# A change to a kernel

A Trainium2 kernel in raw Bass. Each change is traced through the code before it is run; then its result is given, and at the end why.

## The inputs

From the reference program:

~~~python
kernel_name = 'mk_perceiver_d2_seqx_r2_d7f2dc'
~~~

The reference program's inputs, by name, type and shape:

~~~text
x: float32 [1, 512, 512]
ctx_1024: float32 [1, 8192, 512]
mask_S2_ik0: int32 [8192]
L0_xattn_qkv_w: float32 [1536, 512]
L0_xattn_proj_w: float32 [512, 512]
L0_xattn_proj_b: float32 [512]
L0_attn_sin: float32 [2048, 32]
L0_attn_cos: float32 [2048, 32]
L0_attn_decay: float32 [16, 2, 1]
L0_attn_Wq: float32 [512, 512]
L0_attn_Wv: float32 [512, 512]
L0_attn_Wo: float32 [512, 512]
L0_attn_Wg: float32 [512, 512]
L0_attn_ln_g: float32 [512]
L0_attn_ln_b: float32 [512]
L0_ffn_w_gate: float32 [1536, 512]
L0_ffn_w_up: float32 [1536, 512]
L0_ffn_w_down: float32 [512, 1536]
L1_xattn_Wq: float32 [512, 512]
L1_xattn_Wkv: float32 [64, 512]
L1_xattn_Wc: float32 [512, 512]
L1_attn_W_in: float32 [2320, 512]
L1_attn_conv_w: float32 [1280, 4]
L1_attn_conv_b: float32 [1280]
L1_attn_dt_bias: float32 [16]
L1_attn_A_log: float32 [16]
L1_attn_D: float32 [16]
L1_attn_norm_w: float32 [1024]
L1_attn_W_out: float32 [512, 1024]
L1_ffn_w1: float32 [2048, 512]
L1_ffn_conv_w: float32 [2048, 1, 3]
L1_ffn_conv_b: float32 [2048]
L1_ffn_w2: float32 [512, 2048]
~~~

## The kernel

This version passes the check below. Parts that the changes do not touch are left out, as marked.

~~~python
from contextlib import ExitStack
import concourse.bass as bass
from concourse import mybir
F32 = mybir.dt.float32
F16 = mybir.dt.float16
BF16 = mybir.dt.bfloat16
I32 = mybir.dt.int32
U32 = mybir.dt.uint32
ALU = mybir.AluOpType
ACT = mybir.ActivationFunctionType
AX = mybir.AxisListType
RMAX = bass.bass_isa.ReduceOp.max
RADD = bass.bass_isa.ReduceOp.add
P = 128
D = 512
DT = D // P
N = 512
NT = N // P
M = 8192
MT = M // P
CH = 4
NCH = MT // CH
PAIRS = NCH // 2
EPS = 1e-5
ROUND = 12582912.0
FF0 = 1536
F0T = FF0 // P
QB = 32
ATT_H = 16
DH = D // ATT_H
SSM_H = 16
SSM_P = 64
SSM_I = SSM_H * SSM_P
SSM_N = 128
CONV = SSM_I + 2 * SSM_N
CVT = CONV // P
IT = SSM_I // P
PROJ = 2 * SSM_I + 2 * SSM_N + SSM_H
FF1 = 2048
F1T = FF1 // P
QP = PROJ // 4
W_UP = 64.0
NEG = -1e30
Q_SCALE = float(D // 8) ** -0.5
def layout(v, np):
    def arr(name):
        return np.asarray(v[name])
    def blocks32(w):
        o, i = w.shape
        return w.reshape(o // QB, QB, i // P, P // QB, QB).transpose(3, 1, 2, 0, 4).reshape(P, (i // P) * o)
    def columns(x):
        return x.reshape(-1, P).T
# ... lines 53 to 56 left out
    out = {
# ... lines 58 to 70 left out
        "Wk1T": np.tile(wkv[:DH].T, (1, P // DH)), "Wv1T": np.tile(wkv[DH:].T, (1, P // DH)),
# ... lines 72 to 82 left out
def perceiver_kernel(nc, a, out, stages=6):
    ctx = ExitStack()
    with ctx:
        def sb(name, shape, dt):
            return ctx.enter_context(nc.sbuf_tensor(name, shape, dt))
        def sem(name):
            return ctx.enter_context(nc.semaphore(name))
        X = sb("X", [P, NT, D], F32)
        XN = sb("XN", [P, NT, D], F32)
        XT = sb("XT", [P, DT, N], F32)
        IDENT = sb("IDENT", [P, P], F32)
        ONES = sb("ONES", [P, P], F32)
        MEANW = sb("MEANW", [P, P], F32)
        UPPER = sb("UPPER", [P, P], F32)
        IDENTB = sb("IDENTB", [P, P], BF16)
        FUTUREB = sb("FUTUREB", [P, P], BF16)
        ZROW = sb("ZROW", [1, D], F16)
        MASKI = sb("MASKI", [P, MT], I32)
        MASK = sb("MASK", [P, MT], F32)
        W_RECIP = sb("W_RECIP", [P, 8], F32)
        W_MEAN = sb("W_MEAN", [P, 2], F32)
        MASKC = sb("MASKC", [P, 2, CH], F32)
        EPSC = sb("EPSC", [P, 1], F32)
        STATS = sb("STATS", [P, NT, 6], F32)
        MV = sb("MV", [P, NT, 2], F32)
        STD = sb("STD", [P, NT], F32)
        RSTD = sb("RSTD", [P, NT], F32)
        COLS = sb("COLS", [P, 64], F32)
        SM = sb("SM", [P, 64], F32)
        arena = sb("arena", [P, 178 * 256], F32)
        PS = ctx.enter_context(nc.psum_tensor("PS", [P, 8, 512], F32))
        def view(at, shape, dt=F32):
            size = 2 if dt in (F16, BF16) else 4
            n = 1
            for s in shape:
                n *= s
            v = arena[:, at // 4:(at + n * size) // 4]
            if dt != F32:
                v = v.bitcast(dt)
            if len(shape) == 1:
                return v
            if len(shape) == 2:
                return v.rearrange("p (a b) -> p a b", a=shape[0])
            return v.rearrange("p (a b c) -> p a b c", a=shape[0], b=shape[1])
        K = 1024
        def marks(*names):
            return {name: n + 1 for n, name in enumerate(names)}
        PE_MARK = marks("s0_close", "s0_den", "s1_mean", "s1_var", "s4_dt_psum", "s4_sums", "s5_row_psum", "s5_mag_psum", "s5_scale_psum")
        DVE_MARK = marks("s0_mask", "s1_rstd", "w_scale", "s3_memidx", "s4_dtb", "s4_dta", "s4_sums_read", "s5_xinv", "s5_row", "s5_scale",
                          "s5_out_scale")
        ACT_MARK = marks("s1_std", "s4_softplus", "s4_rms")
        POOL_MARK = marks("s0_primed", "const_ready", "s1_wall", "s3_primed", "s3_iota", "s4_pad", "s5_pad")
# ... lines 135 to 147 left out
        ln_rstd = sem("ln_rstd")
        ln_xn = sem("ln_xn")
        xt_psum = sem("xt_psum")
        xt_ready = sem("xt_ready")
        dve_order = sem("dve_order")
        settled = sem("settled")
        act_order = sem("act_order")
        pool_order = sem("pool_order")
        def settle(eng):
            eng.sem_inc(settled, 1)
        def norm_tile(dve, stage, t):
            n = NT * stage + t + 1
            dve.bn_stats(STATS[:, t, :], X[:, t, :]).then_inc(ln_stats, 1)
            dve.wait_ge(ln_stats, n)
            dve.bn_aggr(MV[:, t, :], STATS[:, t, :]).then_inc(ln_var, 1)
            dve.wait_ge(ln_std, n)
            dve.reciprocal(RSTD[:, t:t + 1], STD[:, t:t + 1]).then_inc(ln_rstd, 1)
            dve.wait_ge(ln_rstd, n)
            return dve.tensor_scalar(XN[:, t, :], X[:, t, :], MV[:, t, 0:1], RSTD[:, t:t + 1],
                                     ALU.subtract, ALU.mult)
        def norm_act(act, stage):
            for t in range(NT):
                act.wait_ge(ln_var, NT * stage + t + 1)
                act.activation(STD[:, t:t + 1], MV[:, t, 1:2], ACT.Sqrt, bias=EPSC[:, 0:1]).then_inc(ln_std, 1)
        def add_tile(dve, stage, t):
            dve.wait_ge(out_psum, NT * stage + t + 1)
            dve.tensor_tensor(X[:, t, :], PS[:, 4 + t, :], X[:, t, :], ALU.add).then_inc(x_done, 1)
            dve.wait_ge(x_done, NT * stage + t + 1)
        def turn_tile(pe, stage, t):
            pe.wait_ge(ln_xn, NT * stage + t + 1)
            for c in range(DT):
                ins = pe.transpose(PS[:, c, t * P:(t + 1) * P], XN[:, t, c * P:(c + 1) * P], IDENT[:, :])
                if t == NT - 1:
                    ins.then_inc(xt_psum, 1)
        def matmul_split(pe, out, weights, moving, c, n):
            (w_hi, w_lo), (m_hi, m_lo) = weights, moving
            pe.matmul(out, w_hi, m_hi, start=(c == 0), stop=False)
            pe.matmul(out, w_hi, m_lo, start=False, stop=False)
            return pe.matmul(out, w_lo, m_hi, start=False, stop=(c == n - 1))
        def transpose_x_act(act, stage):
            for c in range(DT):
                act.wait_ge(xt_psum, DT * stage + c + 1)
                act.copy(XT[:, c, :], PS[:, c, :]).then_inc(xt_ready, 1)
        class Order:
            def __init__(self, eng, s):
                self.eng, self.s, self.n = eng, s, 0
            def add(self, n):
                self.n += n
            def __call__(self, ins):
                self.n += 1
                ins.then_inc(self.s, 1)
                self.eng.wait_ge(self.s, self.n)
            def note(self, ins):
                self.n += 1
                ins.then_inc(self.s, 1)
            def wait(self):
                self.eng.wait_ge(self.s, self.n)
        ST = view(0, [MT, N])
        CR = view(128 * K, [2, CH, 512])
        CHI = view(144 * K, [2, CH, 512], F16)
        CLO = view(152 * K, [2, CH, 512], F16)
        QHI = view(160 * K, [DT, N], F16)
        QLO = view(164 * K, [DT, N], F16)
        PHI = view(160 * K, [CH, N], F16)
        PLO = view(172 * K, [CH, N], F16)
        PSUMS = view(164 * K, [N])
        RUNMAX = view(168 * K, [N])
        COLMAX = view(170 * K, [N])
        WQ = view(0, [DT, D])
        WK = view(8 * K, [DT, D])
        WQK = view(16 * K, [DT, D])
        PROJT = XN
        WVT = XT
        O = view(0, [NT, D])
        Z = view(8 * K, [DT, D])
        BIAS = view(16 * K, [D])
# ... lines 224 to 249 left out
        BANKS = 8
        AHEAD_SPLIT = 2
        AHEAD_TILES = CH + 1
        AHEAD_BANK = BANKS
# ... lines 254 to 480 left out
        RW = view(18 * K, [4, DT, D])
        STATE = view(50 * K, [DT, N])
        SQ = STATE
        Y = view(58 * K, [DT, N])
        GATE = view(66 * K, [DT, N])
        RSTDB = view(74 * K, [N])
        WABS = view(0, [2, 2048])
        LAM, LNG, LNB = SM[:, 0:DT], SM[:, DT:2 * DT], SM[:, 2 * DT:3 * DT]
# ... lines 489 to 496 left out
        def s1_loads(sp):
            for n, name in enumerate(("WvT", "WqT", "WgT", "WoT")):
                sp.dma_start(RW[:, n], a[name].rearrange("(t p) c -> p t c", p=P)).then_inc(w_in[1], 16)
            for dst, name in ((LAM, "lam"), (LNG, "lng"), (LNB, "lnb")):
                sp.dma_start(dst, a[name]).then_inc(w_in[1], 16)
        def s1_pool(pool, link):
            scale_pieces(pool, 0, 10)
            pool.wait_ge(s1_abs, 8)
            pool.partition_all_reduce(COLS[:, 56:64], COLS[:, 48:56], P, RADD).then_inc(pool_marks, 1)
        def s1_act(act, link):
            act.wait_ge(x_done, NT * 1)
            for r in range(2):
                act.dma_start(WABS[:, r, :], a["w12"][r]).then_inc(raw_in[r], 16)
            transpose_x_act(act, 1)
            for e in range(DT):
                for r in (2 * e, 2 * e + 1):
                    act.wait_ge(raw_in[r % 2], 16 * (r // 2 + 1))
                    act.activation(WABS[:, r % 2, :], WABS[:, r % 2, :], ACT.Abs,
                                   accum_out=COLS[:, 48 + r:49 + r]).then_inc(s1_abs, 1)
                add_round(act, 3 + e)
                if e < DT - 1:
                    for r in (2 * e + 2, 2 * e + 3):
                        act.wait_ge(s1_abs, r - 1)
                        act.dma_start(WABS[:, r % 2, :], a["w12"][r]).then_inc(raw_in[r % 2], 16)
                act.wait_ge(s1_proj, 3 * e + 3)
                act.activation(GATE[:, e, :], PS[:, (3 * e + 2) % 8, :], ACT.Silu).then_inc(s1_gate, 1)
            add_round(act, 7)
            for e in range(DT):
                act.wait_ge(s1_cent, e + 1)
                act.activation(SQ[:, e, :], Y[:, e, :], ACT.Square).then_inc(s1_sq, 1)
            act.wait_ge(pe_marks, PE_MARK["s1_var"])
            act.activation(RSTDB, PS[:, 5, :], ACT.Sqrt, bias=EPSC[:, 0:1]).then_inc(act_marks, 1)
            norm_act(act, 2)
        def s1_dve(dve, link):
# ... lines 531 to 543 left out
            for e in range(DT):
                dve.tensor_tensor(Y[:, e, :], Y[:, e, :], PS[:, 4, :], ALU.subtract).then_inc(s1_cent, 1)
            dve.wait_ge(act_marks, ACT_MARK["s1_std"])
            dve.reciprocal(RSTDB, RSTDB).then_inc(dve_marks, 1)
# ... lines 548 to 565 left out
        def s1_pe(pe):
            pe.wait_ge(w_in[1], 7 * 16)
            for e in range(DT):
                for n in range(3):
# ... lines 570 to 572 left out
                    for c in range(DT):
                        if g == 0:
                            pe.wait_ge(xt_ready, DT + c + 1)
                        ins = pe.matmul(PS[:, g % 8, :], RW[:, n, c, e * P:(e + 1) * P], XT[:, c, :],
                                        start=(c == 0), stop=(c == DT - 1))
# ... lines 578 to 593 left out
        UP = view(0, [F0T, N])
        GT = view(24 * K, [F0T, N])
        SG = view(48 * K, [F0T, N])
        PIECE = FF0
        PIECES = 3 * F0T * D // PIECE
        FRAW = view(76 * K, [4, PIECE])
        NBLK = PIECE // QB
        BSC = view(100 * K, [PIECES, NBLK])
        BRC = view(102 * K + 512, [PIECES, NBLK])
        FW = view(106 * K, [3, F0T * D])
        FWP = view(106 * K, [PIECES, PIECE])
        GTW = FW[:, 0].rearrange("p (t o) -> p t o", t=DT)
        UPW = FW[:, 1].rearrange("p (t o) -> p t o", t=DT)
        DNW = FW[:, 2].rearrange("p (t o) -> p t o", t=F0T)
        TILE_MAG = SM[:, 40:64].rearrange("p (a b) -> p a b", a=2)
        SLICES = 3
        PER = F0T // SLICES
        AM = COLS[:, 8:13]
        AR = COLS[:, 16:21]
        SC = COLS[:, 24:29]
        RC = COLS[:, 32:37]
        s2_raw = [sem(f"s2_raw{i}") for i in range(4)]
        s2_brc = sem("s2_brc")
        s2_scaled = sem("s2_scaled")
        s2_rounded = sem("s2_rounded")
        s2_w = sem("s2_w")
        s2_scale = sem("s2_scale")
        s2_mag = sem("s2_mag")
        s2_tmag = sem("s2_tmag")
        s2_all = sem("s2_all")
        s2_up_psum = sem("s2_up_psum")
        s2_up = sem("s2_up")
        s2_gt_psum = sem("s2_gt_psum")
        s2_gt = sem("s2_gt")
# ... lines 628 to 635 left out
        def s2_loads(sp):
            for p in range(PIECES):
                if p >= 4:
                    sp.wait_ge(s2_w, p - 3)
                sp.dma_start(FRAW[:, p % 4, :], a["ffnB"][p]).then_inc(s2_raw[p % 4], 16)
        def requantise(dve, link, p):
            if p < PIECES:
                dve.wait_ge(s2_raw[p % 4], 16 * (p // 4 + 1))
                w = FRAW[:, p % 4, :].rearrange("p (k s) -> p k s", s=QB)
                link(dve.tensor_reduce(BSC[:, p, :], w, AX.X, ALU.max, apply_absolute_value=True))
                link(dve.tensor_scalar(BSC[:, p, :], BSC[:, p, :], 1.0 / 7.0, 1e-12, ALU.mult, ALU.max))
                dve.reciprocal(BRC[:, p, :], BSC[:, p, :]).then_inc(s2_brc, 1)
            if p >= 2:
                p -= 2
                w = FRAW[:, p % 4, :].rearrange("p (k s) -> p k s", s=QB)
                dve.wait_ge(s2_rounded, p + 1)
                link(dve.scalar_tensor_tensor(out=w, in0=w, scalar=ROUND,
                                              in1=BSC[:, p, :].unsqueeze(2).to_broadcast([P, NBLK, QB]),
                                              op0=ALU.subtract, op1=ALU.mult))
                dve.transpose(FWP[:, p, :], FRAW[:, p % 4, :]).then_inc(s2_w, 1)
        def scale_pieces(pool, start, end):
            for p in range(start, end):
                w = FRAW[:, p % 4, :].rearrange("p (k s) -> p k s", s=QB)
                pool.wait_ge(s2_brc, p + 1)
                pool.tensor_tensor(w, w, BRC[:, p, :].unsqueeze(2).to_broadcast([P, NBLK, QB]),
                                   ALU.mult).then_inc(s2_scaled, 1)
        def add_round(act, p):
            act.wait_ge(s2_scaled, p + 1)
            act.activation(FRAW[:, p % 4, :], FRAW[:, p % 4, :], ACT.Copy, bias=ROUND).then_inc(s2_rounded, 1)
        def tiles(v, k):
            return v[:, k * PER:(k + 1) * PER, :]
        def s2_pool(pool, link):
            for n in range(4):
                if n == 1:
                    scale_pieces(pool, 10, PIECES)
                pool.wait_ge(s2_mag, n + 1)
                pool.partition_all_reduce(AR[:, n:n + 1], AM[:, n:n + 1], P, RMAX).then_inc(s2_all, 1)
            pool.wait_ge(s2_scale, 4)
            for k in range(SLICES):
                link(pool.tensor_scalar(tiles(UP, k), tiles(UP, k), RC[:, 3:4], ROUND, ALU.mult, ALU.add))
                pool.tensor_scalar(tiles(UP, k), tiles(UP, k), -ROUND, SC[:, 3:4], ALU.add, ALU.mult).then_inc(s2_up_q, 1)
            pool.wait_ge(s2_mag, 5)
            pool.partition_all_reduce(AR[:, 4:5], AM[:, 4:5], P, RMAX).then_inc(s2_all, 1)
        def take_up(act, start, end):
            for g in range(start, end):
                act.wait_ge(s2_up_psum, g + 1)
                act.copy(UP[:, g, :], PS[:, (F0T + g) % 8, :]).then_inc(s2_up, 1)
        def s2_act(act, link):
            transpose_x_act(act, 2)
            for g in range(F0T):
                act.wait_ge(s2_gt_psum, g + 1)
                act.copy(GT[:, g, :], PS[:, g % 8, :]).then_inc(s2_gt, 1)
                if g % 2 == 0 and g < 8:
                    add_round(act, 8 + g // 2)
            act.wait_ge(s2_scale, 2)
            for k in range(SLICES):
                act.activation(tiles(GT, k), tiles(GT, k), ACT.Copy, scale=RC[:, 1:2], bias=ROUND).then_inc(s2_gt_r, 1)
            take_up(act, 0, 3)
            for k in range(SLICES):
                act.wait_ge(s2_gt_q, k + 1)
                act.activation(tiles(SG, k), tiles(GT, k), ACT.Sigmoid).then_inc(s2_sg, 1)
                take_up(act, 3 + k, 4 + k)
            for k in range(SLICES):
                act.wait_ge(s2_sg, k + 1)
                act.activation(tiles(SG, k), tiles(SG, k), ACT.Copy, scale=65536.0, bias=ROUND).then_inc(s2_sg_r, 1)
                take_up(act, 6 + k, 7 + k)
            take_up(act, 9, F0T)
            act.wait_ge(s2_scale, 3)
            for k in range(SLICES):
                act.activation(tiles(GT, k), tiles(GT, k), ACT.Copy, scale=RC[:, 2:3], bias=ROUND).then_inc(s2_p_r, 1)
            act.wait_ge(s2_scale, 5)
            for k in range(SLICES):
                act.activation(tiles(GT, k), tiles(GT, k), ACT.Copy, scale=RC[:, 4:5], bias=ROUND).then_inc(s2_h_r, 1)
            norm_act(act, 3)
        def s2_dve(dve, link):
            def scale_of(n, last=None):
                dve.wait_ge(s2_all, n + 1)
                if last is not None:
                    link(dve.tensor_scalar(AR[:, n:n + 1], AR[:, n:n + 1], SC[:, last:last + 1], None, ALU.mult))
                link(dve.tensor_scalar(SC[:, n:n + 1], AR[:, n:n + 1], 1.0 / 32767.0, 1e-12, ALU.mult, ALU.max))
                if last is None:
                    dve.reciprocal(RC[:, n:n + 1], SC[:, n:n + 1]).then_inc(s2_scale, 1)
                else:
                    link(dve.reciprocal(RC[:, n:n + 1], SC[:, n:n + 1]))
                    dve.tensor_scalar(RC[:, n:n + 1], RC[:, n:n + 1], SC[:, last:last + 1], None,
                                      ALU.mult).then_inc(s2_scale, 1)
                dve.wait_ge(s2_scale, n + 1)
# ... lines 723 to 725 left out
            link(dve.tensor_scalar(XN[:, :, :], XN[:, :, :], RC[:, 0:1], ROUND, ALU.mult, ALU.add))
            for t in range(NT):
                dve.tensor_scalar(XN[:, t, :], XN[:, t, :], ROUND, SC[:, 0:1], ALU.subtract, ALU.mult).then_inc(ln_xn, 1)
            def tile_magnitude(n, v, g, copied):
                dve.wait_ge(copied, g + 1)
                dve.tensor_reduce(TILE_MAG[:, n, g:g + 1], v[:, g, :], AX.X, ALU.max,
                                  apply_absolute_value=True).then_inc(s2_tmag, 1)
            for g in range(F0T):
                tile_magnitude(0, GT, g, s2_gt)
                if g % 2 and g < 8:
                    requantise(dve, link, 10 + g // 2)
            dve.wait_ge(s2_tmag, NT + F0T)
            dve.tensor_reduce(AM[:, 1:2], TILE_MAG[:, 0, :], AX.X, ALU.max).then_inc(s2_mag, 1)
            scale_of(1)
# ... lines 740 to 745 left out
            for k in range(SLICES):
# ... lines 747 to 752 left out
                if k < 2:
                    for g in range(4 + 2 * k, 6 + 2 * k):
                        tile_magnitude(1, UP, g, s2_up)
            dve.wait_ge(s2_tmag, NT + F0T + 8 + SLICES)
            dve.tensor_reduce(AM[:, 2:3], TILE_MAG[:, 0, 0:SLICES], AX.X, ALU.max).then_inc(s2_mag, 1)
            scale_of(2)
            for g in range(8, F0T):
                tile_magnitude(1, UP, g, s2_up)
            dve.wait_ge(s2_tmag, NT + 2 * F0T + SLICES)
            dve.tensor_reduce(AM[:, 3:4], TILE_MAG[:, 1, :], AX.X, ALU.max).then_inc(s2_mag, 1)
            scale_of(3)
            for k in range(SLICES):
# ... lines 765 to 768 left out
                dve.tensor_reduce(TILE_MAG[:, 1, k:k + 1], tiles(GT, k), AX.XY, ALU.max,
                                  apply_absolute_value=True).then_inc(s2_tmag, 1)
            dve.wait_ge(s2_tmag, NT + 2 * F0T + 2 * SLICES)
            dve.tensor_reduce(AM[:, 4:5], TILE_MAG[:, 1, 0:SLICES], AX.X, ALU.max).then_inc(s2_mag, 1)
            scale_of(4, last=2)
# ... lines 774 to 780 left out
        def s2_pe(pe):
            for t in range(NT):
                turn_tile(pe, 2, t)
            for n, (w, psum) in enumerate(((GTW, s2_gt_psum), (UPW, s2_up_psum))):
                pe.wait_ge(s2_w, 4 * n + 4)
                for g in range(F0T):
                    at = n * F0T + g
                    if at >= 8:
                        if at - 8 < F0T:
                            pe.wait_ge(s2_gt, at - 7)
                        else:
                            pe.wait_ge(s2_up, at - 7 - F0T)
                    for c in range(DT):
                        if at == 0:
                            pe.wait_ge(xt_ready, DT * 2 + c + 1)
                        ins = pe.matmul(PS[:, at % 8, :], w[:, c, g * P:(g + 1) * P], XT[:, c, :],
                                        start=(c == 0), stop=(c == DT - 1))
                    ins.then_inc(psum, 1)
            pe.wait_ge(s2_w, PIECES)
            for g in range(F0T):
                pe.wait_ge(s2_hid, g // PER + 1)
                for t in range(NT):
                    ins = pe.matmul(PS[:, 4 + t, :], GT[:, g, t * P:(t + 1) * P], DNW[:, g, :],
                                    start=(g == 0), stop=(g == F0T - 1))
                    if g == F0T - 1:
                        ins.then_inc(out_psum, 1)
            for t in range(NT):
                turn_tile(pe, 3, t)
# ... lines 809 to 818 left out
        QS = view(146 * K, [DT, N])
        TRAW = view(154 * K, [2048])
        TMID = view(162 * K, [2048])
        TOP8 = view(170 * K, [2, NT, 8])
        IDX8 = view(171 * K, [2, NT, 8], U32)
        TOPV = view(172 * K, [NCH, NT])
        TOPI = view(172 * K + 512, [NCH, NT])
        FROM_END = view(173 * K, [NCH, NT], I32)
        FROM_ENDF = view(173 * K + 512, [NCH, NT])
        BEST = view(174 * K, [NT])
        MEMIDX = view(174 * K + 64, [NT], U32)
        NMAX = view(174 * K + 512, [NT * ATT_H])
        RS3 = view(175 * K, [NT * ATT_H])
        MEM = view(106 * K, [NT, D])
        MEMT = view(114 * K, [DT, N])
        MKT = view(122 * K, [N])
        MVAL = view(124 * K, [NT, DH])
        PB = view(126 * K, [6, N])
        ATTT = view(138 * K, [DT, N])
        PTB = view(154 * K, [2, NT, N])
        WINH = view(0, [4 * DT, QP], F16)
        WINL = view(18 * K + 512, [4 * DT, QP], F16)
        WINRAW = [XN[:, 2 * b:2 * b + 2, :].rearrange("p a b -> p (a b)")[:, 0:QP] for b in range(2)]
        UNITS = NT * ATT_H
        LAG = 4
# ... lines 844 to 875 left out
        def s3_sp(sp):
            sp.wait_ge(s2_w, PIECES)
            sp.dma_start(WQ1, a["Wq1T"].rearrange("(t p) c -> p t c", p=P)).then_inc(w_in[3], 16)
            sp.dma_start(WK1, a["Wk1T"].rearrange("(t p) c -> p t c", p=P)).then_inc(w_in[3], 16)
# ... lines 880 to 943 left out
            def turn(u):
                h, t = u // NT, u % NT
                act.wait_ge(s3_pt_psum, u + 1)
                if h >= 2:
                    act.wait_ge(s3_pv, h - 1)
                act.copy(PTB[:, h % 2, :, t * P:(t + 1) * P],
                         PS[:, 4 + u % 2, :].rearrange("p (m l) -> p m l", m=NT)).then_inc(s3_pt[1], 1)
# ... lines 951 to 1001 left out
            def turn(u):
                h, t = u // NT, u % NT
                dve.wait_ge(s3_pt_psum, u + 1)
                if h >= 2:
                    dve.wait_ge(s3_pv, h - 1)
                dve.tensor_copy(PTB[:, h % 2, :, t * P:(t + 1) * P],
                                PS[:, 4 + u % 2, :].rearrange("p (m l) -> p m l", m=NT)).then_inc(s3_pt[0], 1)
# ... lines 1009 to 1021 left out
        def s3_pe(pe):
            pe.wait_ge(w_in[3], 64)
            for e in range(DT):
                for c in range(DT):
                    if e == 0:
                        pe.wait_ge(xt_ready, DT * 3 + c + 1)
                    ins = pe.matmul(PS[:, 4 + e, :], WQ1[:, c, e * P:(e + 1) * P], XT[:, c, :],
                                    start=(c == 0), stop=(c == DT - 1))
# ... lines 1030 to 1063 left out
            def logits(u):
                h, t = u // NT, u % NT
                rows = slice(DH * (h % 4), DH * (h % 4) + DH)
                if u >= 4:
                    pe.wait_ge(s3_p, u - 3)
                pe.matmul(PS[:, u % 4, :], QS[rows, h // 4, t * P:(t + 1) * P], MKT[rows, :],
                          start=True, stop=True).then_inc(s3_logits, 1)
            def turn(u):
                pe.wait_ge(s3_pn, u + 1)
                if u >= 2:
                    pe.wait_ge(s3_pt[u % 2], u // 2)
                for m in range(NT):
                    ins = pe.transpose(PS[:, 4 + u % 2, m * P:(m + 1) * P], PB[:, u % 6, m * P:(m + 1) * P],
                                       IDENT[:, :])
                ins.then_inc(s3_pt_psum, 1)
            def weigh(h):
                pe.wait_ge(s3_pt[0], 2 * h + 2)
                pe.wait_ge(s3_pt[1], 2 * h + 2)
                if h >= 8:
                    pe.wait_ge(s3_attt, h // 4 - 1)
                for m in range(NT):
                    ins = pe.matmul(PS[DH * (h % 4):DH * (h % 4) + DH, 6 + (h // 4) % 2, :], MVAL[:, m, :],
                                    PTB[:, h % 2, m, :], start=(m == 0), stop=(m == NT - 1))
                ins.then_inc(s3_pv, 1)
# ... lines 1088 to 1102 left out
            turn_tile(pe, 4, NT - 1)
        WIN_HI = view(0, [DT, PROJ], F16)
        WIN_LO = view(18 * K + 512, [DT, PROJ], F16)
        XT_HI = XT[:, 0:2, :].rearrange("p a b -> p (a b)").bitcast(F16).rearrange("p (c n) -> p c n", c=DT)
        XT_LO = XT[:, 2:4, :].rearrange("p a b -> p (a b)").bitcast(F16).rearrange("p (c n) -> p c n", c=DT)
        WOUT = view(37 * K, [IT, D])
        XBC = view(85 * K, [CVT, N + 3])
        CV = view(106 * K, [CVT, N])
        ZG = view(127 * K, [NT, SSM_I])
        YS = view(143 * K, [NT, SSM_I])
        DTX = view(85 * K, [SSM_I + SSM_P])
        WDTX = view(90 * K, [SSM_I])
        DECAY = view(94 * K, [SSM_H, P])
        BNAT = view(163 * K, [P])
        HS = view(102 * K, [SSM_I])
        TMP = view(159 * K, [SSM_I])
        YT = view(106 * K, [IT, N])
        SMALL = 164 * K
        CONVW = view(SMALL, [CVT, 4])
        CONVB = view(SMALL + 256, [CVT])
        DTB = view(SMALL + 512, [SSM_H])
        ALOG = view(SMALL + 768, [SSM_H])
        SSMD = view(SMALL + 1024, [SSM_H])
        NORMW = view(SMALL + 1280, [IT])
        DTV = view(SMALL + 1536, [NT, SSM_H])
        DTA = view(SMALL + 1792, [NT, SSM_H])
        DTVA = view(SMALL + 1536, [2 * NT, SSM_H])
        SUMS = view(SMALL + 3584, [2, NT, SSM_H])
        DTE = view(SMALL + 2048, [NT, SSM_H])
        LA = view(SMALL + 2304, [3, SSM_H])
        ELA = view(SMALL + 2560, [3, SSM_H])
        NLA = view(SMALL + 2816, [SSM_H])
        MS = view(SMALL + 3072, [NT])
        RMS = view(SMALL + 3328, [NT])
        s4_xt_hi = sem("s4_xt_hi")
        s4_conv_psum = sem("s4_conv_psum")
        s4_conv_in = sem("s4_conv_in")
        s4_conv = sem("s4_conv")
# ... lines 1141 to 1153 left out
        s4_state = sem("s4_state")
        s4_hs = sem("s4_hs")
        s4_ys = sem("s4_ys")
        s4_ms = sem("s4_ms")
        s4_yn = sem("s4_yn")
        s4_yt_psum = sem("s4_yt_psum")
        s4_yt = sem("s4_yt")
        def heads(v, n=SSM_H):
            return v.rearrange("p (h c) -> p h c", h=n)
        def s4_loads(sp):
            sp.dma_start(WOUT, a["WoutT"].rearrange("(t p) c -> p t c", p=P)).then_inc(w_in[4], 16)
        def s4_sp(sp):
            sp.wait_ge(x_done, NT * 4)
            for dst, name in ((CONVW, "convw"), (CONVB, "convb"), (NORMW, "normw")):
                sp.dma_start(dst, a[name]).then_inc(small_in, 16)
            for dst, name in ((DTB, "dtb"), (ALOG, "alog"), (SSMD, "ssmd")):
                sp.dma_start(dst, a[name].partition_broadcast(P)).then_inc(small_in, 16)
        def s4_pool(pool, link):
            pool.wait_ge(x_done, NT * 4)
            pool.memset(XBC[:, :, 0:3], 0.0).then_inc(pool_marks, 1)
        def s4_act(act, link):
            for c in range(DT):
                act.wait_ge(xt_psum, DT * 4 + c + 1)
                act.copy(XT_HI[:, c, :], PS[:, c, :]).then_inc(s4_xt_hi, 1)
            act.wait_ge(dve_marks, DVE_MARK["s4_dtb"])
            link(act.activation(DTE, DTV, ACT.Abs))
            link(act.activation(DTE, DTE, ACT.Exp, scale=-1.0))
            act.wait_ge(small_in, 8 * 16)
            link(act.activation(ALOG, ALOG, ACT.Exp))
            act.activation(DTE, DTE, ACT.Ln, bias=1.0).then_inc(act_marks, 1)
            for g in range(CVT + 2):
                if g < CVT:
                    act.wait_ge(s4_conv_psum, g + 1)
                    act.activation(XBC[:, g, 3:], PS[:, g % 4, :], ACT.Copy, scale=1.0 / W_UP).then_inc(s4_conv_in, 1)
                if g >= 2:
                    act.wait_ge(s4_conv, g - 1)
                    act.activation(CV[:, g - 2, :], CV[:, g - 2, :], ACT.Silu).then_inc(s4_cv, 1)
            for g in range(2 * NT):
                act.wait_ge(s4_z_psum, g + 1)
                act.activation(ZG[:, g // 2, (g % 2) * 512:(g % 2 + 1) * 512], PS[:, 4 + g % 2, :],
                               ACT.Silu, scale=1.0 / W_UP).then_inc(s4_z, 1)
            for q in range(NT):
                act.wait_ge(s4_la, q + 1)
                act.activation(ELA, LA, ACT.Exp).then_inc(s4_ela, 1)
                if q:
                    act.wait_ge(s4_intra, q)
                for h in range(SSM_H):
                    act.wait_ge(s4_decay_psum, (SSM_H * q + h) // 4 + 1)
                    ins = act.activation(DECAY[:, h, :], PS[:, 4 + h // 4, (h % 4) * P:(h % 4 + 1) * P], ACT.Exp,
                                         bias=NLA[:, h:h + 1])
                    if h % 4 == 3:
                        ins.then_inc(s4_decay, 1)
            for q in range(NT):
                act.wait_ge(s4_ys, q + 1)
                act.activation(ZG[:, q, :], YS[:, q, :], ACT.Square, accum_out=MS[:, q:q + 1]).then_inc(s4_ms, 1)
                act.wait_ge(s4_ms, q + 1)
            act.activation(RMS, MS, ACT.Sqrt, scale=1.0 / SSM_I, bias=EPSC[:, 0:1]).then_inc(act_marks, 1)
            for c in range(IT):
                act.wait_ge(s4_yt_psum, c + 1)
                if c == 0:
                    act.wait_ge(small_in, 8 * 16)
                act.activation(YT[:, c, :], PS[:, c % 4, :], ACT.Copy, scale=NORMW[:, c:c + 1]).then_inc(s4_yt, 1)
            norm_act(act, 5)
        def s4_dve(dve, link):
            for c in range(DT):
                dve.wait_ge(s4_xt_hi, c + 1)
                dve.tensor_tensor(XT_LO[:, c, :], PS[:, c, :], XT_HI[:, c, :], ALU.subtract).then_inc(xt_ready, 1)
            dve.wait_ge(small_in, 8 * 16)
            dve.wait_ge(pe_marks, PE_MARK["s4_dt_psum"])
            dve.scalar_tensor_tensor(out=DTV, in0=PS[:, 6, :].rearrange("p (t c) -> p t c", t=NT)[:, :, P - SSM_H:],
# ... lines 1224 to 1248 left out
            for q in range(NT):
# ... lines 1250 to 1254 left out
                link(dve.tensor_scalar(NLA, LA[:, 0, :], -1.0, None, ALU.mult))
                dve.tensor_tensor(LA[:, 1, :], LA[:, 2, :], LA[:, 0, :], ALU.subtract).then_inc(s4_la, 1)
                link(dve.tensor_copy(BNAT, PS[:, 2, 0:P]))
                xs = PS[:, 0:2, :].rearrange("p a (h c) -> p (a h) c", c=SSM_P)
# ... lines 1259 to 1278 left out
                dve.wait_ge(s4_z, 2 * q + 2)
                dve.tensor_tensor(YS[:, q, :], YS[:, q, :], ZG[:, q, :], ALU.mult).then_inc(s4_ys, 1)
                dve.wait_ge(s4_hs, q + 1)
                link(dve.tensor_tensor(heads(HS), heads(HS), ELA[:, 2, :].unsqueeze(2).to_broadcast([P, SSM_H, SSM_P]),
# ... lines 1283 to 1287 left out
            for q in range(NT):
                dve.tensor_scalar(YS[:, q, :], YS[:, q, :], RMS[:, q:q + 1], None, ALU.mult).then_inc(s4_yn, 1)
            for t in range(NT):
                add_tile(dve, 4, t)
                quantise_row_tile(dve, link, t)
        def s4_pe(pe):
            pe.wait_ge(s3_win_lo, 4 * DT + 2)
            for t in range(NT):
                cols = slice(t * P, (t + 1) * P)
                for c in range(DT):
                    if t == 0:
                        pe.wait_ge(xt_ready, DT * 4 + c + 1)
                    ins = matmul_split(pe, PS[:, 6, cols], (XT_HI[:, c, cols], XT_LO[:, c, cols]),
                                       (WIN_HI[:, c, PROJ - P:PROJ], WIN_LO[:, c, PROJ - P:PROJ]), c, DT)
# ... lines 1302 to 1326 left out
            for q in range(NT):
# ... lines 1328 to 1333 left out
                pe.transpose(PS[:, 2, 0:P], CV[:, IT, cols], IDENT[:, :])
                pe.matmul(PS[:, 3, 0:P], CV[:, IT, cols], CV[:, IT + 1, cols], start=True, stop=True).then_inc(s4_small, 1)
                if q == 0:
                    pe.wait_ge(dve_marks, DVE_MARK["s4_sums_read"])
# ... lines 1338 to 1379 left out
        XQT = view(85 * K, [DT, N], BF16)
        HT = view(89 * K, [F1T, N + 2])
        CO = view(122 * K, [F1T, N])
        HQ = view(154 * K, [F1T, N], BF16)
        ROWSC = view(170 * K, [N])
        AMX = view(172 * K, [N])
        FCW = view(0, [F1T, 3])
        FCB = view(1 * K, [F1T])
        HABS = view(2 * K, [4, N])
        TAP1 = view(10 * K, [2, N])
        XCL = COLS[:, 0:4]
        XSC = COLS[:, 4:8]
        XINV = COLS[:, 8:12]
        HCL = COLS[:, 12:16]
        HSC = COLS[:, 16:20]
        OSC = COLS[:, 20:24]
        s5_h_psum = sem("s5_h_psum")
        s5_h = sem("s5_h")
        s5_tap0 = sem("s5_tap0")
        s5_tap1 = sem("s5_tap1")
        s5_tap = sem("s5_tap")
        s5_conv = sem("s5_conv")
        s5_silu = sem("s5_silu")
        s5_habs = sem("s5_habs")
        s5_mag = sem("s5_mag")
        s5_scaled = sem("s5_scaled")
        s5_rounded = sem("s5_rounded")
        s5_hq = sem("s5_hq")
        def s5_sp(sp):
            sp.wait_ge(x_done, NT * 5)
            sp.dma_start(FCW, a["fconvw"]).then_inc(w_in[5], 16)
            sp.dma_start(FCB, a["fconvb"]).then_inc(w_in[5], 16)
        def s5_pool(pool, link):
            pool.wait_ge(x_done, NT * 5)
            pool.memset(HT[:, :, 0:1], 0.0)
            pool.memset(HT[:, :, N + 1:N + 2], 0.0).then_inc(pool_marks, 1)
            for g in range(F1T):
                pool.wait_ge(s5_h, g + 1)
                if g >= 2:
                    pool.wait_ge(s5_tap, g - 1)
                pool.tensor_scalar(TAP1[:, g % 2, :], HT[:, g, 1:N + 1], FCW[:, g, 1:2], 1.0,
                                   ALU.mult, ALU.mult).then_inc(s5_tap1, 1)
                pool.wait_ge(s5_tap0, g + 1)
                pool.wait_ge(s5_tap1, g + 1)
                pool.tensor_tensor(CO[:, g, :], CO[:, g, :], TAP1[:, g % 2, :], ALU.add).then_inc(s5_tap, 1)
            for g in range(F1T):
                pool.wait_ge(s5_rounded, g + 1)
                pool.tensor_scalar(HQ[:, g, :], CO[:, g, :], 1.0, -ROUND, ALU.mult, ALU.add).then_inc(s5_hq, 1)
        def s5_act(act, link):
            for c in range(DT):
                act.wait_ge(xt_psum, DT * 5 + c + 1)
                act.copy(XQT[:, c, :], PS[:, c, :]).then_inc(xt_ready, 1)
            act.wait_ge(w_in[5], 32)
            act.wait_ge(pool_marks, POOL_MARK["s5_pad"])
            for g in range(F1T + 2):
# ... lines 1435 to 1438 left out
                if g >= 2:
                    d = g - 2
                    act.wait_ge(s5_conv, d + 1)
                    act.activation(CO[:, d, :], CO[:, d, :], ACT.Silu).then_inc(s5_silu, 1)
                    act.wait_ge(s5_silu, d + 1)
                    if d >= 4:
                        act.wait_ge(s5_mag, d - 2)
                    act.activation(HABS[:, d % 4, :], CO[:, d, :], ACT.Abs).then_inc(s5_habs, 1)
            for g in range(F1T):
                act.wait_ge(s5_scaled, g + 1)
                act.activation(CO[:, g, :], CO[:, g, :], ACT.Copy, bias=ROUND).then_inc(s5_rounded, 1)
        def quantise_row_tile(dve, link, t):
            link(norm_tile(dve, 5, t))
            link(dve.tensor_reduce(XCL[:, t:t + 1], XN[:, t, :], AX.X, ALU.max, apply_absolute_value=True))
            link(dve.tensor_scalar(XCL[:, t:t + 1], XCL[:, t:t + 1], 1e-5, None, ALU.max))
            link(dve.reciprocal(XSC[:, t:t + 1], XCL[:, t:t + 1]))
            link(dve.tensor_scalar(XSC[:, t:t + 1], XSC[:, t:t + 1], 127.0, None, ALU.mult))
            link(dve.tensor_scalar(XN[:, t, :], XN[:, t, :], XSC[:, t:t + 1], ROUND, ALU.mult, ALU.add))
            dve.tensor_scalar(XN[:, t, :], XN[:, t, :], ROUND, None, ALU.subtract).then_inc(ln_xn, 1)
        def s5_dve(dve, link):
            dve.tensor_scalar(XINV, XCL, 1.0 / 127.0, W_MEAN[:, 0:1], ALU.mult, ALU.mult).then_inc(dve_marks, 1)
# ... lines 1460 to 1464 left out
            for g in range(F1T + 4):
                if g < F1T:
                    dve.wait_ge(s5_h_psum, g + 1)
                    dve.tensor_tensor(HT[:, g, 1:N + 1], PS[:, g % 8, :], ROWSC, ALU.mult).then_inc(s5_h, 1)
                if 2 <= g < F1T + 2:
                    d = g - 2
                    dve.wait_ge(s5_tap, d + 1)
                    dve.scalar_tensor_tensor(out=CO[:, d, :], in0=HT[:, d, 2:N + 2], scalar=FCW[:, d, 2:3],
                                             in1=CO[:, d, :], op0=ALU.mult, op1=ALU.add).then_inc(s5_conv, 1)
                if g >= 4:
                    d = g - 4
# ... lines 1476 to 1481 left out
            link(dve.reciprocal(HSC, HCL))
            dve.tensor_scalar(HSC, HSC, 127.0, None, ALU.mult).then_inc(dve_marks, 1)
            dve.tensor_scalar(OSC, HCL, 1.0 / 127.0, W_MEAN[:, 1:2], ALU.mult, ALU.mult).then_inc(dve_marks, 1)
            dve.wait_ge(pe_marks, PE_MARK["s5_scale_psum"])
            for g in range(F1T):
                dve.tensor_tensor(CO[:, g, :], CO[:, g, :], PS[:, 6, :], ALU.mult).then_inc(s5_scaled, 1)
            dve.wait_ge(dve_marks, DVE_MARK["s5_out_scale"])
            for t in range(NT):
# ... lines 1490 to 1492 left out
        def s5_pe(pe):
# ... lines 1494 to 1500 left out
            for g in range(F1T):
                if g >= 8:
                    pe.wait_ge(s5_h, g - 7)
                for c in range(DT):
                    if g == 0:
                        pe.wait_ge(xt_ready, DT * 5 + c + 1)
                    ins = pe.matmul(PS[:, g % 8, :], W1B[:, c, g * P:(g + 1) * P], XQT[:, c, :],
                                    start=(c == 0), stop=(c == DT - 1))
# ... lines 1509 to 1525 left out
        SP_PARTS = [s0_sp, (lambda *a: None), (lambda *a: None), s3_sp, s4_sp, s5_sp]
        POOL_PARTS = [s0_pool, s1_pool, s2_pool, s3_pool, s4_pool, s5_pool]
        ACT_PARTS = [s0_act, s1_act, s2_act, s3_act, s4_act, s5_act]
        DVE_PARTS = [s0_dve, s1_dve, s2_dve, s3_dve, s4_dve, s5_dve]
        PE_PARTS = [s0_pe, s1_pe, s2_pe, s3_pe, s4_pe, s5_pe]
# ... lines 1531 to 1533 left out
        def _(sp):
            sp.dma_start(X[:, :, :], a["x"].rearrange("(t p) c -> p t c", p=P)).then_inc(x_in, 16)
            for part in SP_PARTS[:stages]:
                part(sp)
            sp.wait_ge(x_done, NT * stages)
            sp.dma_start(out.rearrange("(t p) c -> p t c", p=P), X[:, :, :]).then_inc(out_done, 16)
            sp.wait_ge(out_done, 16)
        @block.gpsimd
        def _(pool):
            link = Order(pool, pool_order)
            setup_pool(pool, link)
            for part in POOL_PARTS[:stages]:
                part(pool, link)
        @block.scalar
        def _(act):
            link = Order(act, act_order)
            act.wait_ge(pool_marks, POOL_MARK["const_ready"])
            for part in ACT_PARTS[:stages]:
                part(act, link)
        @block.vector
        def _(dve):
            link = Order(dve, dve_order)
            dve.wait_ge(x_in, 16)
            dve.wait_ge(pool_marks, POOL_MARK["const_ready"])
            for part in DVE_PARTS[:stages]:
                part(dve, link)
        @block.tensor
        def _(pe):
            pe.wait_ge(pool_marks, POOL_MARK["const_ready"])
            for part in PE_PARTS[:stages]:
                part(pe)
def kernel(**inputs):
# ... lines 1566 to 1571 left out
    for name, value in layout(inputs, np).items():
        value = np.ascontiguousarray(value)
        arrays[f"in_{name}"] = value
        aps[name] = nc.dram_tensor(f"in_{name}", value.shape, mb.dt.from_np(value.dtype), kind="ExternalInput").ap()
    out = nc.dram_tensor("out_latents", (N, D), F32, kind="ExternalOutput").ap()
# ... lines 1577 to 1580 left out
~~~

## The check

Each version is built for the chip and then run in the instruction-level simulator with its race detector on. The run must end, and the outputs must be finite and agree with the reference within bounds. A version can fail by a data race, a semaphore race, a deadlock, NaN or inf, wrong values, a read of memory that it has not written, or a refusal by the build. The simulator fills memory that was never written with NaN and refuses most reads of bytes that still belong to an earlier tile. The race detector takes semaphore waits and drains, with what follows from them, as order. Queue order serves between TensorE's matmuls and transposes, except in the row-tile case below; on another engine it does not order a compute instruction's write after an earlier compute instruction's read, whatever the distance. It also counts as data races, when nothing orders them, two engines on one PSUM bank and 32-partition quadrant, reads included; two matmuls from different row tiles of one tiling mode into one bank and quadrant; and two Pool instructions in which different Q7 cores both read or both write the same 16 partitions, the cores being counted from each operand's start partition. A wait on an engine's compute instruction covers its earlier compute instructions. Most reads of SBUF or PSUM bytes last written under another tensor's name are refused, padding included.

## Change 1, to the kernel above

~~~diff
--- before.py
+++ after.py
@@ -148,6 +148,7 @@
         ln_rstd = sem("ln_rstd")
         ln_xn = sem("ln_xn")
         xt_psum = sem("xt_psum")
+        xt_hi = sem("xt_hi")
         xt_ready = sem("xt_ready")
         dve_order = sem("dve_order")
         settled = sem("settled")
@@ -202,6 +203,16 @@
                 ins.then_inc(self.s, 1)
             def wait(self):
                 self.eng.wait_ge(self.s, self.n)
+        XT_HI = XT[:, 0:2, :].rearrange("p a b -> p (a b)").bitcast(F16).rearrange("p (c n) -> p c n", c=DT)
+        XT_LO = XT[:, 2:4, :].rearrange("p a b -> p (a b)").bitcast(F16).rearrange("p (c n) -> p c n", c=DT)
+        def split_x_act(act, stage):
+            for c in range(DT):
+                act.wait_ge(xt_psum, DT * stage + c + 1)
+                act.copy(XT_HI[:, c, :], PS[:, c, :]).then_inc(xt_hi, 1)
+        def split_x_dve(dve, before):
+            for c in range(DT):
+                dve.wait_ge(xt_hi, DT * before + c + 1)
+                dve.tensor_tensor(XT_LO[:, c, :], PS[:, c, :], XT_HI[:, c, :], ALU.subtract).then_inc(xt_ready, 1)
         ST = view(0, [MT, N])
         CR = view(128 * K, [2, CH, 512])
         CHI = view(144 * K, [2, CH, 512], F16)
@@ -500,7 +511,7 @@
             for dst, name in ((LAM, "lam"), (LNG, "lng"), (LNB, "lnb")):
                 sp.dma_start(dst, a[name]).then_inc(w_in[1], 16)
         def s1_pool(pool, link):
-            scale_pieces(pool, 0, 10)
+            scale_pieces(pool, 0, 9)
             pool.wait_ge(s1_abs, 8)
             pool.partition_all_reduce(COLS[:, 56:64], COLS[:, 48:56], P, RADD).then_inc(pool_marks, 1)
         def s1_act(act, link):
@@ -600,11 +611,13 @@
         NBLK = PIECE // QB
         BSC = view(100 * K, [PIECES, NBLK])
         BRC = view(102 * K + 512, [PIECES, NBLK])
-        FW = view(106 * K, [3, F0T * D])
-        FWP = view(106 * K, [PIECES, PIECE])
-        GTW = FW[:, 0].rearrange("p (t o) -> p t o", t=DT)
-        UPW = FW[:, 1].rearrange("p (t o) -> p t o", t=DT)
-        DNW = FW[:, 2].rearrange("p (t o) -> p t o", t=F0T)
+        SPLIT = 8
+        FW_HI = view(106 * K, [SPLIT, PIECE], F16)
+        FW_LO = view(130 * K, [SPLIT, PIECE], F16)
+        FWP = view(154 * K, [PIECES - SPLIT, PIECE])
+        GU_HI = view(106 * K, [2, DT, FF0], F16)
+        GU_LO = view(130 * K, [2, DT, FF0], F16)
+        DNW = view(154 * K, [F0T, D])
         TILE_MAG = SM[:, 40:64].rearrange("p (a b) -> p a b", a=2)
         SLICES = 3
         PER = F0T // SLICES
@@ -617,6 +630,8 @@
         s2_scaled = sem("s2_scaled")
         s2_rounded = sem("s2_rounded")
         s2_w = sem("s2_w")
+        s2_w_hi = sem("s2_w_hi")
+        s2_w_lo = sem("s2_w_lo")
         s2_scale = sem("s2_scale")
         s2_mag = sem("s2_mag")
         s2_tmag = sem("s2_tmag")
@@ -645,6 +660,9 @@
                 link(dve.tensor_reduce(BSC[:, p, :], w, AX.X, ALU.max, apply_absolute_value=True))
                 link(dve.tensor_scalar(BSC[:, p, :], BSC[:, p, :], 1.0 / 7.0, 1e-12, ALU.mult, ALU.max))
                 dve.reciprocal(BRC[:, p, :], BSC[:, p, :]).then_inc(s2_brc, 1)
+                if p < SPLIT:
+                    dve.wait_ge(s2_brc, p + 1)
+                    link(dve.tensor_scalar(BSC[:, p, :], BSC[:, p, :], W_UP, None, ALU.mult))
             if p >= 2:
                 p -= 2
                 w = FRAW[:, p % 4, :].rearrange("p (k s) -> p k s", s=QB)
@@ -652,22 +670,32 @@
                 link(dve.scalar_tensor_tensor(out=w, in0=w, scalar=ROUND,
                                               in1=BSC[:, p, :].unsqueeze(2).to_broadcast([P, NBLK, QB]),
                                               op0=ALU.subtract, op1=ALU.mult))
-                dve.transpose(FWP[:, p, :], FRAW[:, p % 4, :]).then_inc(s2_w, 1)
+                if p >= 2:
+                    dve.wait_ge(s2_w_lo, min(p - 1, SPLIT))
+                dve.transpose(FWP[:, p % 2 if p < SPLIT else p - SPLIT, :], FRAW[:, p % 4, :]).then_inc(s2_w, 1)
+        def piece_low(pool, p):
+            pool.wait_ge(s2_w_hi, p + 1)
+            pool.tensor_tensor(FW_LO[:, p, :], FWP[:, p % 2, :], FW_HI[:, p, :], ALU.subtract).then_inc(s2_w_lo, 1)
         def scale_pieces(pool, start, end):
             for p in range(start, end):
                 w = FRAW[:, p % 4, :].rearrange("p (k s) -> p k s", s=QB)
                 pool.wait_ge(s2_brc, p + 1)
                 pool.tensor_tensor(w, w, BRC[:, p, :].unsqueeze(2).to_broadcast([P, NBLK, QB]),
                                    ALU.mult).then_inc(s2_scaled, 1)
+                if 3 <= p < SPLIT + 3:
+                    piece_low(pool, p - 3)
         def add_round(act, p):
             act.wait_ge(s2_scaled, p + 1)
             act.activation(FRAW[:, p % 4, :], FRAW[:, p % 4, :], ACT.Copy, bias=ROUND).then_inc(s2_rounded, 1)
+            if 2 <= p < SPLIT + 2:
+                act.wait_ge(s2_w, p - 1)
+                act.activation(FW_HI[:, p - 2, :], FWP[:, p % 2, :], ACT.Copy).then_inc(s2_w_hi, 1)
         def tiles(v, k):
             return v[:, k * PER:(k + 1) * PER, :]
         def s2_pool(pool, link):
             for n in range(4):
                 if n == 1:
-                    scale_pieces(pool, 10, PIECES)
+                    scale_pieces(pool, 9, PIECES)
                 pool.wait_ge(s2_mag, n + 1)
                 pool.partition_all_reduce(AR[:, n:n + 1], AM[:, n:n + 1], P, RMAX).then_inc(s2_all, 1)
             pool.wait_ge(s2_scale, 4)
@@ -679,12 +707,12 @@
         def take_up(act, start, end):
             for g in range(start, end):
                 act.wait_ge(s2_up_psum, g + 1)
-                act.copy(UP[:, g, :], PS[:, (F0T + g) % 8, :]).then_inc(s2_up, 1)
+                act.activation(UP[:, g, :], PS[:, (F0T + g) % 8, :], ACT.Copy, scale=1.0 / W_UP).then_inc(s2_up, 1)
         def s2_act(act, link):
-            transpose_x_act(act, 2)
+            split_x_act(act, 2)
             for g in range(F0T):
                 act.wait_ge(s2_gt_psum, g + 1)
-                act.copy(GT[:, g, :], PS[:, g % 8, :]).then_inc(s2_gt, 1)
+                act.activation(GT[:, g, :], PS[:, g % 8, :], ACT.Copy, scale=1.0 / W_UP).then_inc(s2_gt, 1)
                 if g % 2 == 0 and g < 8:
                     add_round(act, 8 + g // 2)
             act.wait_ge(s2_scale, 2)
@@ -726,6 +754,7 @@
             link(dve.tensor_scalar(XN[:, :, :], XN[:, :, :], RC[:, 0:1], ROUND, ALU.mult, ALU.add))
             for t in range(NT):
                 dve.tensor_scalar(XN[:, t, :], XN[:, t, :], ROUND, SC[:, 0:1], ALU.subtract, ALU.mult).then_inc(ln_xn, 1)
+            split_x_dve(dve, 0)
             def tile_magnitude(n, v, g, copied):
                 dve.wait_ge(copied, g + 1)
                 dve.tensor_reduce(TILE_MAG[:, n, g:g + 1], v[:, g, :], AX.X, ALU.max,
@@ -781,8 +810,8 @@
         def s2_pe(pe):
             for t in range(NT):
                 turn_tile(pe, 2, t)
-            for n, (w, psum) in enumerate(((GTW, s2_gt_psum), (UPW, s2_up_psum))):
-                pe.wait_ge(s2_w, 4 * n + 4)
+            for n, psum in enumerate((s2_gt_psum, s2_up_psum)):
+                pe.wait_ge(s2_w_lo, 4 * n + 4)
                 for g in range(F0T):
                     at = n * F0T + g
                     if at >= 8:
@@ -793,8 +822,9 @@
                     for c in range(DT):
                         if at == 0:
                             pe.wait_ge(xt_ready, DT * 2 + c + 1)
-                        ins = pe.matmul(PS[:, at % 8, :], w[:, c, g * P:(g + 1) * P], XT[:, c, :],
-                                        start=(c == 0), stop=(c == DT - 1))
+                        cols = slice(g * P, (g + 1) * P)
+                        ins = matmul_split(pe, PS[:, at % 8, :], (GU_HI[:, n, c, cols], GU_LO[:, n, c, cols]),
+                                           (XT_HI[:, c, :], XT_LO[:, c, :]), c, DT)
                     ins.then_inc(psum, 1)
             pe.wait_ge(s2_w, PIECES)
             for g in range(F0T):
@@ -1103,8 +1133,6 @@
             turn_tile(pe, 4, NT - 1)
         WIN_HI = view(0, [DT, PROJ], F16)
         WIN_LO = view(18 * K + 512, [DT, PROJ], F16)
-        XT_HI = XT[:, 0:2, :].rearrange("p a b -> p (a b)").bitcast(F16).rearrange("p (c n) -> p c n", c=DT)
-        XT_LO = XT[:, 2:4, :].rearrange("p a b -> p (a b)").bitcast(F16).rearrange("p (c n) -> p c n", c=DT)
         WOUT = view(37 * K, [IT, D])
         XBC = view(85 * K, [CVT, N + 3])
         CV = view(106 * K, [CVT, N])
@@ -1134,7 +1162,6 @@
         NLA = view(SMALL + 2816, [SSM_H])
         MS = view(SMALL + 3072, [NT])
         RMS = view(SMALL + 3328, [NT])
-        s4_xt_hi = sem("s4_xt_hi")
         s4_conv_psum = sem("s4_conv_psum")
         s4_conv_in = sem("s4_conv_in")
         s4_conv = sem("s4_conv")
@@ -1154,7 +1181,6 @@
         s4_state = sem("s4_state")
         s4_hs = sem("s4_hs")
         s4_ys = sem("s4_ys")
-        s4_ms = sem("s4_ms")
         s4_yn = sem("s4_yn")
         s4_yt_psum = sem("s4_yt_psum")
         s4_yt = sem("s4_yt")
@@ -1172,9 +1198,7 @@
             pool.wait_ge(x_done, NT * 4)
             pool.memset(XBC[:, :, 0:3], 0.0).then_inc(pool_marks, 1)
         def s4_act(act, link):
-            for c in range(DT):
-                act.wait_ge(xt_psum, DT * 4 + c + 1)
-                act.copy(XT_HI[:, c, :], PS[:, c, :]).then_inc(s4_xt_hi, 1)
+            split_x_act(act, 4)
             act.wait_ge(dve_marks, DVE_MARK["s4_dtb"])
             link(act.activation(DTE, DTV, ACT.Abs))
             link(act.activation(DTE, DTE, ACT.Exp, scale=-1.0))
@@ -1205,8 +1229,7 @@
                         ins.then_inc(s4_decay, 1)
             for q in range(NT):
                 act.wait_ge(s4_ys, q + 1)
-                act.activation(ZG[:, q, :], YS[:, q, :], ACT.Square, accum_out=MS[:, q:q + 1]).then_inc(s4_ms, 1)
-                act.wait_ge(s4_ms, q + 1)
+                link(act.activation(ZG[:, q, :], YS[:, q, :], ACT.Square, accum_out=MS[:, q:q + 1]))
             act.activation(RMS, MS, ACT.Sqrt, scale=1.0 / SSM_I, bias=EPSC[:, 0:1]).then_inc(act_marks, 1)
             for c in range(IT):
                 act.wait_ge(s4_yt_psum, c + 1)
@@ -1215,9 +1238,7 @@
                 act.activation(YT[:, c, :], PS[:, c % 4, :], ACT.Copy, scale=NORMW[:, c:c + 1]).then_inc(s4_yt, 1)
             norm_act(act, 5)
         def s4_dve(dve, link):
-            for c in range(DT):
-                dve.wait_ge(s4_xt_hi, c + 1)
-                dve.tensor_tensor(XT_LO[:, c, :], PS[:, c, :], XT_HI[:, c, :], ALU.subtract).then_inc(xt_ready, 1)
+            split_x_dve(dve, 1)
             dve.wait_ge(small_in, 8 * 16)
             dve.wait_ge(pe_marks, PE_MARK["s4_dt_psum"])
             dve.scalar_tensor_tensor(out=DTV, in0=PS[:, 6, :].rearrange("p (t c) -> p t c", t=NT)[:, :, P - SSM_H:],
@@ -1396,10 +1417,8 @@
         s5_h_psum = sem("s5_h_psum")
         s5_h = sem("s5_h")
         s5_tap0 = sem("s5_tap0")
-        s5_tap1 = sem("s5_tap1")
         s5_tap = sem("s5_tap")
         s5_conv = sem("s5_conv")
-        s5_silu = sem("s5_silu")
         s5_habs = sem("s5_habs")
         s5_mag = sem("s5_mag")
         s5_scaled = sem("s5_scaled")
@@ -1417,10 +1436,9 @@
                 pool.wait_ge(s5_h, g + 1)
                 if g >= 2:
                     pool.wait_ge(s5_tap, g - 1)
-                pool.tensor_scalar(TAP1[:, g % 2, :], HT[:, g, 1:N + 1], FCW[:, g, 1:2], 1.0,
-                                   ALU.mult, ALU.mult).then_inc(s5_tap1, 1)
+                link(pool.tensor_scalar(TAP1[:, g % 2, :], HT[:, g, 1:N + 1], FCW[:, g, 1:2], 1.0,
+                                        ALU.mult, ALU.mult))
                 pool.wait_ge(s5_tap0, g + 1)
-                pool.wait_ge(s5_tap1, g + 1)
                 pool.tensor_tensor(CO[:, g, :], CO[:, g, :], TAP1[:, g % 2, :], ALU.add).then_inc(s5_tap, 1)
             for g in range(F1T):
                 pool.wait_ge(s5_rounded, g + 1)
@@ -1439,8 +1457,7 @@
                 if g >= 2:
                     d = g - 2
                     act.wait_ge(s5_conv, d + 1)
-                    act.activation(CO[:, d, :], CO[:, d, :], ACT.Silu).then_inc(s5_silu, 1)
-                    act.wait_ge(s5_silu, d + 1)
+                    link(act.activation(CO[:, d, :], CO[:, d, :], ACT.Silu))
                     if d >= 4:
                         act.wait_ge(s5_mag, d - 2)
                     act.activation(HABS[:, d % 4, :], CO[:, d, :], ACT.Abs).then_inc(s5_habs, 1)
~~~

### Trace

1. Hunks in order.
 - `xt_hi` is added. `XT_HI`/`XT_LO`, `split_x_act` and `split_x_dve` move up beside `Order`.
 - `s1_pool` scales pieces 0..8 instead of 0..9, and `s2_pool` starts at 9.
 - `FW` and fp32 `GTW`/`UPW` become `FW_HI`/`FW_LO` (fp16, 8 pieces each), a 4-slot fp32 `FWP`, `GU_HI`/`GU_LO` and `DNW`.
 - `s2_w_hi` and `s2_w_lo` are added. `requantise` multiplies BSC by 64 for p < 8 and waits before its transpose. `piece_low` (Pool) and the hi cast (Act) are new.
 - `take_up` and the GT copy scale by 1/64. Stage 2 uses the split XT on Act and DVE, and PE uses `matmul_split`.
 - Stage 4 uses the shared helpers. `s4_ms`, `s5_tap1` and `s5_silu` become `link`.

2. Layout. PIECES = 3·12·512/1536 = 12. FW_HI is 8·1536·2 = 24 KiB, 106K..130K. FW_LO is 130K..154K. FWP is 4·6 KiB = 24 KiB, 154K..178K. The arena is 178·1024 bytes, so the end is exact and equals the old end (106K + 72K). GU_HI `[2, DT, FF0]` has three dims, which `view` handles. Piece p = 4n + c sits at `GU_HI[:, n, c]`, because PIECE = FF0. DNW piece 8+k is slot k, three 512-wide blocks each, as the old `FW[:, 2]`. The indices agree.

3. FWP slot reuse. Are old contents overwritten early? Piece 2 into slot 0 waits `s2_w_lo >= 1` (low 0 done). Piece 7 into slot 1 waits 6 (low 5). Piece 8 into slot 0 waits 7 (low 6), piece 9 into slot 1 waits 8 (low 7), and pieces 10 and 11 use unused slots 2 and 3. The Act read comes first, since `piece_low` waits `s2_w_hi, p + 1`. Both readers are covered by that one wait.

4. Parity. `add_round(p)` reads `FWP[:, p % 2]` for piece p-2, the same parity, after `s2_w >= p-1`. `piece_low(p)` uses p % 2. Every read follows its writer.

5. BSC times 64. BRC must come from the unscaled value: `dve.wait_ge(s2_brc, p + 1)` stands between the reciprocal and the in-place multiply, and `link` orders the later read. Pieces 0..7 become 64·w, and 1/W_UP is applied on both gate and up evacuation. Pieces 8..11 remain unscaled, and the down matmul has no scale. Values are consistent.

6. Deadlock, first trips. requantise(2) transposes piece 0 after `s2_rounded >= 1` and has no low wait. add_round(2) needs scaled 3 and then s2_w >= 1, supplied by requantise(2). Pool scales piece 3 (brc 4, requantise(3)), then low 0 needs hi 0 from add_round(2). requantise(3) transposes piece 1 with no low wait. requantise(4) transposes piece 2, needing rounded 3 and low 0, and low 0 needs only brc 4. No cycle.

7. Middle trip. add_round(5) needs s2_w >= 4, from requantise(5), which needs rounded 4 and w_lo >= 2 (low 1, after scale 4). Scale 4 needs brc 5, from requantise(4). In general the new Act wait falls in the same requantise(p) call whose brc add_round(p) already needed, so unseen placement of these calls in s1_dve adds no dependence of call order.

8. The stage boundary, where Pool ranges move. s1_pool's last trip p = 8 needs brc 9 (requantise(8)), then low 5 needs hi 5 in add_round(7), after Act's e loop. requantise(9) transposes piece 7: rounded 8 and w_lo >= 6, which is low 5. Does Pool block on something DVE provides only after requantise(9)? Low 5 comes before both `s1_abs` and `s2_mag`, so it does not. The all-reduce for the weight means comes after low 5; the old order put scale 9, hence requantise(9)'s brc, before it, so DVE was already committed there, and the whole call has now been shown to finish.

9. Stage 2 trips. add_round(8) at g = 0: scaled 9 is scale 8, s2_w >= 7 is piece 6 from requantise(8); hi 6 follows. Pool after `s2_mag` 1: scale 9 (brc 10), low 6. DVE g = 1 requantise(10): rounded 9, w_lo >= 7 is low 6. Act g = 2 add_round(9): scaled 10, s2_w >= 8 from requantise(9); hi 7. Pool scale 10 (brc 11) and low 7. DVE g = 3 requantise(11): rounded 10, w_lo >= 8. Then g = 5 and g = 7 need rounded 11 (Act g = 4) and 12 (Act g = 6). Gate PE waits w_lo 4 and its first 8 banks need no freeing, so Act reaches g = 6. Up waits w_lo 8, which has come by then. The chain ends.

10. PSUM and XT in stage 2. Act copies bank c, then DVE reads bank c after xt_hi c+1; Act is then on another bank. PE's first write to bank 0 waits `xt_ready` 9, after DVE's read of bank 0; banks 1..3 are written only after xt_ready 12. Overwriting XT is ordered behind stage 1's matmuls through `xt_psum`, whose PE increments come after them. xt_hi counts 0..4 in stage 2 and 5..8 in stage 4, matching `before` 0 and 1.

11. Is `xt_ready` a semaphore race, with Act in stage 1, DVE in stage 2 and Act again later? Act's stage 1 increments are consumed by PE before the stage 2 transposes, which gate DVE's. PE takes all four of DVE's before transposing for stage 3. Each wait has one possible set of increments.

12. Region history. Slots 0 and 1 (154K..166K) overlap stage 0's CLO, QHI, PHI, QLO and PSUMS; FW_HI/FW_LO lie over ST, CR, CHI and CLO. FRAW at 76K also lies over ST, so loads already follow stage 0's main pass; the exact stage 0 tail lines are left out. Stage 1 stays below 76K. At the far end, GU_HI now lives until the up matmuls. MEM at 106K is stage 3; the lines that write it are left out, while Pool's own last stage 2 step needs `s2_mag` 5, after the up results.

13. Operand legality. Pool reads fp32 and fp16 in SBUF and writes fp16, touching no PSUM. PE gets fp16 on both sides into fp32 PSUM, where each output is at most one bank. DVE has one PSUM input. Start is at c = 0 only, stop on the last of twelve matmuls.

14. Accuracy. Hi plus lo keeps about 22 bits, the factor 64 lifts the weights' low parts from subnormals, and lo·lo is dropped. The error is far below a 1/32767 quantising step, though a few roundings may flip.

15. Link replacements. `link` increments act_order or pool_order and waits at once. MS before Sqrt, CO silu before Abs, and TAP1 before the add stay ordered. `s5_tap0` and `s5_tap >= g-1` remain. Semaphores: three added, four removed.

16. Forecast: no failure follows from the printed lines. The riskiest access is the transpose into a two-slot FWP still read by Act and Pool, closed by `dve.wait_ge(s2_w_lo, min(p - 1, SPLIT))` with `pool.wait_ge(s2_w_hi, p + 1)`. The leftover risk is in the unseen stage 0 tail. A pass is expected.

Verdict before the run: it passes the check (chance of passing: 88 in 100).

### Result

The version passed the check.

## Why change 1 passed

A near version deadlocked:

~~~text
DeadlockException: Deadlock detected!
simulate(): machine quiescent with 73 timeline(s) still parked — deadlock:
  core 0 I-1191: parked on SemWait { wait: SyncWait { sync_type: semaphore, id: 116, ant_name: Some("ln_var"), wait_mode: sem_ge_imm, wait_value: Some(9), wait_reg: None }, receive_overhead_ns: 8 }
  core 0 I-151: parked on SemWait { wait: SyncWait { sync_type: semaphore, id: 168, ant_name: Some("s2_w"), wait_mode: sem_ge_imm, wait_value: Some(12), wait_reg: None }, receive_overhead_ns: 0 }
[cut]
~~~

From that version to this one:

~~~diff
--- before.py
+++ after.py
@@ -512,5 +512,5 @@
                 sp.dma_start(dst, a[name]).then_inc(w_in[1], 16)
         def s1_pool(pool, link):
-            scale_pieces(pool, 0, 10)
+            scale_pieces(pool, 0, 9)
             pool.wait_ge(s1_abs, 8)
             pool.partition_all_reduce(COLS[:, 56:64], COLS[:, 48:56], P, RADD).then_inc(pool_marks, 1)
@@ -696,5 +696,5 @@
             for n in range(4):
                 if n == 1:
-                    scale_pieces(pool, 10, PIECES)
+                    scale_pieces(pool, 9, PIECES)
                 pool.wait_ge(s2_mag, n + 1)
                 pool.partition_all_reduce(AR[:, n:n + 1], AM[:, n:n + 1], P, RMAX).then_inc(s2_all, 1)
~~~

The weak point is the boundary between stages, because `scale_pieces` now also calls `piece_low(pool, p - 3)`, which waits on Act through `pool.wait_ge(s2_w_hi, p + 1)`. `scale_pieces(pool, 0, 9)` keeps it right. Its last trip, p = 8, runs low 5, which needs `s2_w_hi >= 6`. That comes from `add_round(act, 7)`, still inside `s1_act`.

The near version ran p = 9 in `s1_pool`. That trip runs low 6 and needs `s2_w_hi >= 7`, which only `add_round(act, 8)` gives. This call stands in `s2_act` behind `norm_act(act, 2)` and `s2_gt_psum >= 1`. The gate matmuls need `ln_xn` of stage 2, hence `scale_of(0)` and `s2_all >= 1`, hence Pool's all-reduce, queued behind the blocked trip. The cycle closes on printed lines except for the call of `scale_of(0)`, which is left out and is inferred from the printed use of `RC[:, 0:1]` before `ln_xn`.

The message fits: `ln_var` 9 is `norm_act(act, 2)` at t = 0, so Act never reached `add_round(act, 8)`. `s2_w` 12 is a wait for all PIECES, a consequence. DVE had not even issued that `bn_aggr`; likely it was held by the weight all-reduce that Pool had not reached, but that wait is left out and Pool's own entry is cut. The rule, waits in program order on each queue, comes from the code.

On a chip. No chip run of this version is shown, and a pass in the simulator leaves that open.

The trace in hindsight. Step 8 decided it: low 5 needs hi 5 from `add_round(7)`, inside stage 1; step 9 then places low 6 after `add_round(8)` and the first all-reduce. These are the two sides of the near version's cycle, though the trace did not say what p = 9 in `s1_pool` would do.

Step 6 is false in "low 0 needs only brc 4": low 0 also waits `s2_w_hi >= 1`, so `add_round(act, 2)` and `s2_w >= 1`, as the same step says earlier.

Step 12 rested on left-out lines for the stage 0 tail and the stage 3 writes at 106K; step 7 covered the unseen calls in `s1_dve` by argument. The pass settles these for the checker. Step 14's error estimate was not computed, and the pass shows only that the bounds held.

To carry over. When a helper loop gains a wait on another engine, recheck each place where the loop is split between stages: the last trip before the split may wait only on increments which that engine issues without needing anything queued behind this loop.
